# A change to a kernel

A Trainium2 kernel in raw Bass. Each change is traced through the code before it is run; then its result is given, and at the end why.

## The inputs

The reference program's inputs, by name, type and shape:

~~~text
x: float32 [32, 32, 512]
cond_128: float32 [32, 128]
fside_S_0: float32 [32]
L0_cond_weight: float32 [32, 8, 9]
L0_cond_c_weight: float32 [32, 128]
L0_ffn_w_gate: float32 [8, 170, 64]
L0_ffn_w_up: float32 [8, 170, 64]
L0_ffn_w_down: float32 [8, 64, 170]
L1_cond_W0: float32 [128, 128]
L1_cond_b0: float32 [128]
L1_cond_W1: float32 [128, 128]
L1_cond_b1: float32 [128]
L1_cond_W2: float32 [128, 8]
L1_cond_b2: float32 [8]
L1_cond_weight: float32 [8, 32, 32, 1]
L1_cond_bias_k: float32 [8, 32]
L1_ffn_gate_w: float32 [32, 512]
L1_ffn_expert_w: float32 [32, 512, 512]
L1_ffn_expert_b: float32 [32, 512]
~~~

## The kernel

This version passes the check below. Parts that the changes do not touch are left out, as marked.

~~~python
import concourse.bass as bass
from concourse import mybir
from contextlib import ExitStack
F32 = mybir.dt.float32
F32R = mybir.dt.float32r
BF16 = mybir.dt.bfloat16
I32 = mybir.dt.int32
U32 = mybir.dt.uint32
ALU = mybir.AluOpType
ACT = mybir.ActivationFunctionType
AX = mybir.AxisListType
P = 128
NB, CH, D = 32, 32, 512
TOK = NB * CH
NT = TOK // P
# ... lines 16 to 19 left out
OCT = 8
IN8, HID8, OUT8 = D // OCT, 170, D // OCT
OB = P // OCT
HC = -(-HID8 // OB)
HALF = TOK // 2
TPH = NT // 2
BW = HC * IN8
KC = 8
E = 32
DC = D // P
U = 8
NW = 2 * U
# ... lines 32 to 50 stand in the diff
    "nets": (("cond", NB), ("cwt", CH), ("w0", P), ("w1", P), ("w2", KC), ("b01", 2), ("rows", CH + KC)),
    "mix": (("perm", OCT * P // 2), ("wrep", CH * KC), ("bkr", KC)),
    "kept": (("cbf", CB_W // 2), ("gwt", DC * E), ("rec", NT * 2 * 4)),
}
NETS, MIX, KEPT = (sum(w for _, w in GROUPS[g]) for g in ("nets", "mix", "kept"))
def split(ap, group):
    out, at = [], 0
    for _, w in GROUPS[group]:
# ... lines 59 to 61 left out
def build_adaln_ffn(nc, a):
    ctx = ExitStack()
    with ctx:
# ... lines 65 to 67 left out
        r_tab = dram("r_tab", (2 * TOK, D), F32)
        r_tab_v = r_tab.rearrange("(p j k) d -> p j k d", j=NT, k=2)
        slots = dram("slots", ((CHUNKS + 1) * P * E, 4), I32)
        slots_v = slots.rearrange("(c p e) w -> c p e w", p=P, e=E)
# ... lines 72 to 77 left out
        def put(name, shape, dt, at):
            return nc.alloc_sbuf_tensor_at(name, shape, dt, offset=at)
        def own(name, shape, dt):
            n = 4 if dt != BF16 else 2
            for s in shape[1:]:
                n *= s
            return put(name, shape, dt, region(n))
        class Cursor:
            def __init__(self, at, size):
                self.at, self.end = at, at + size
            def put(self, name, shape, dt):
                n = 4 if dt != BF16 else 2
                for s in shape[1:]:
                    n *= s
                t = put(name, shape, dt, self.at)
                self.at += -(-n // 32) * 32
                assert self.at <= self.end, name
                return t
        MB = R * HC * P * 4
        YB = R * TOK * 4
# ... lines 98 to 135 left out
        prod = sw.put("prod", [P, CH, KC], F32)
        aggt = sw.put("aggt", [P, CH], F32)
        convt = put("convt", [P, 2, R, P], F32, r_yr)
        ex = Cursor(r_w, EARLY * DC * D * 4 + 2 * MB + 2 * YB + 2 * HC * HALF * 4 + HC * D * 4)
        wbuf = ex.put("wbuf", [P, NW, DC, D], F32)
# ... lines 141 to 147 stand in the diff
        cbf, gwt, rec = split(kept[:], "kept")
        cbf = cbf.bitcast(BF16)
        gwt = gwt.rearrange("p (c e) -> p c e", e=E)
# ... lines 151 to 158 stand in the diff
        attx = own("attx", [P, NT, KC], F32)
        aggb = own("aggb", [P, NT], F32)
        wsc = own("wsc", [P, 3], F32)
        thr = own("thr", [P, 3], F32)
        nthr = own("nthr", [P, 3], F32)
# ... lines 164 to 166 left out
        ix = own("ix", [P, 8], U32)
        oh = own("oh", [P, 2, E], F32)
        gap_th = own("gap_th", [P, 2], F32)
        gap, th = gap_th[:, 0:1], gap_th[:, 1:2]
        comb = own("comb", [P, NT, E], F32)
# ... lines 172 to 183 stand in the diff
        PG, PU = bank[2:4], bank[5:7]
        PD = (bank[4], bank[7])
        G, UU, DN = bank[0:2], bank[2:4], bank[5:7]
        BY, BT = bank[4], bank[7]
        EBB = (DN[0], G[1], UU[1], DN[1])
        XT, RS = bank[0:2], bank[2:4]
# ... lines 190 to 193 left out
        def sem(name):
            return ctx.enter_context(nc.semaphore(name))
        wc_in, cf_in, nets_in, mix_in, sel_in, kept_in, eb_in = (
            sem(s) for s in ("wc_in", "cf_in", "nets_in", "mix_in", "sel_in", "kept_in", "eb_in"))
        base_in = [sem(f"base_in{m}") for m in range(3)]
        XPG = (0, 1, 2, 4, 8)
# ... lines 200 to 206 stand in the diff
        att_mm, att_max, att_exp, att_done = (sem(s) for s in ("att_mm", "att_max", "att_exp", "att_done"))
        attx_mm, attx_done, mix_done = (sem(s) for s in ("attx_mm", "attx_done", "mix_done"))
        asum_done, scale_mm, thr_done, tern_done = (sem(s) for s in ("asum_done", "scale_mm", "thr_done", "tern_done"))
        pg_mm, pg_done, pu_mm, pu_done, pd_mm, pd_done = (sem(s) for s in ("pg_mm", "pg_done", "pu_mm", "pu_done", "pd_mm", "pd_done"))
        conv_mm, convt_done, y0hi_done, y0lo_done = (sem(s) for s in ("conv_mm", "convt_done", "y0hi_done", "y0lo_done"))
        g_mm, u_mm, silu_done, h_done, hhi_done, hlo_done = (sem(s) for s in ("g_mm", "u_mm", "silu_done", "h_done", "hhi_done", "hlo_done"))
        d_mm, acc_done = sem("d_mm"), sem("acc_done")
        y_mm, y_done, yt_mm, yt_done, lg_mm = (sem(s) for s in ("y_mm", "y_done", "yt_mm", "yt_done", "lg_mm"))
        y_stored = [sem(f"y_stored{i}") for i in range(2)]
        gap_done, th_done, choice_done, pos_mm, slots_done, combt_done, eb_mm, acc2_done = (
            sem(s) for s in ("gap_done", "th_done", "choice_done", "pos_mm", "slots_done", "combt_done", "eb_mm", "acc2_done"))
        recs_out = sem("recs_out")
# ... lines 219 to 236 stand in the diff
        def batches_by(i):
            return min(len(BATCHES), (i + 1) * len(BATCHES) // (TABLES - 1))
# ... lines 239 to 241 left out
        def _(sp):
# ... lines 243 to 250 left out
            sp.dma_start(kept[:], a["kept"]).then_inc(kept_in, 16)
            sp.dma_start(eb[:], a["eb"]).then_inc(eb_in, 16)
# ... lines 253 to 316 stand in the diff
        @block.gpsimd
        def _(pool):
            for g in range(NT):
                pool.wait_ge(y0hi_done, g + 1)
                nc.gpsimd.tensor_tensor(y0lo[:, :, P * g:P * (g + 1)], convt[:, g % 2], y0hi[:, :, P * g:P * (g + 1)].bitcast(F32), ALU.subtract).then_inc(y0lo_done, 1)
# ... lines 322 to 332 stand in the diff
                                            in_=rec[:, j, k], in_offset=None).then_inc(recs_out, 16)
# ... lines 334 to 372 stand in the diff
            act.dma_start(cf[:], a["cf"]).then_inc(cf_in, 16)
            for m in range(3):
# ... lines 375 to 377 left out
                nc.scalar.activation(mag[:], base[:, m], ACT.Abs, accum_out=asum[:, m:m + 1]).then_inc(asum_done, 1)
            for hm, bcol, h, hd in ((h1_mm, 0, h1, h1_done), (h2_mm, 1, h2, h2_done)):
                act.wait_ge(hm, 1)
                nc.scalar.activation(h[:], BY[:, NB * bcol:NB * (bcol + 1)], ACT.Gelu, bias=b01[:, bcol:bcol + 1]).then_inc(hd, 1)
                if bcol == 0:
                    act.wait_ge(cb_mm, 1)
                    for h_ in range(2):
                        nc.scalar.activation(cb[:].rearrange("p n c -> p (n c)")[:, 512 * h_:512 * (h_ + 1)], CBB[h_][:], ACT.Copy).then_inc(cb_done, 1)
            def conv_hi(g):
                act.wait_ge(convt_done, g + 1)
                nc.scalar.activation(y0hi[:, :, P * g:P * (g + 1)], convt[:, g % 2], ACT.Copy).then_inc(y0hi_done, 1)
# ... lines 389 to 394 left out
            def down_table(k):
                act.wait_ge(pd_mm, k + 1)
# ... lines 397 to 434 left out
            def combt_evac(half):
# ... lines 436 to 438 left out
                nc.scalar.activation(combT[:, TPH * half:TPH * (half + 1)].rearrange("e j t -> e (j t)"),
                                     (G[1], BY)[half][0:E, :], ACT.Copy).then_inc(combt_done, 1)
            def weight_tanh(j):
                act.wait_ge(gap_done, j + 1)
                nc.scalar.activation(th, gap, ACT.Tanh, scale=0.5).then_inc(th_done, 1)
            act.wait_ge(tern_done, 3)
            for half in range(2):
# ... lines 446 to 466 left out
                if half == 0:
                    weight_tanh(TPH - 2)
            combt_evac(0)
            weight_tanh(NT - 2)
            y_evac(NT - 1)
# ... lines 472 to 494 stand in the diff
            act.wait_ge(out_done, 16 * NT)
        @block.vector
        def _(dve):
            chain = [0]
            def link(*results):
                for ins in results:
                    chain[0] += 1
                    ins.then_inc(dve_chain, 1)
                dve.wait_ge(dve_chain, chain[0])
            dve.wait_ge(cf_in, 16)
            dve.wait_ge(ctx_mm, 1)
            nc.vector.tensor_tensor(diag[:], BT[0:NB, 0:CH].unsqueeze(1).to_broadcast([NB, NB, CH]),
                                    ident[0:NB, 0:NB].unsqueeze(2).to_broadcast([NB, NB, CH]), ALU.mult).then_inc(diag_done, 1)
            def scales(m0, m1):
                dve.wait_ge(scale_mm, min(m0 + 1, 2))
                link(nc.vector.tensor_scalar(wsc[:, m0:m1], BT[:, 32 + m0:32 + m1], 1.0 / (OCT * HID8 * IN8), None, ALU.mult))
                nc.vector.engine_nop().then_inc(thr_done, 1)
                link(nc.vector.tensor_scalar(thr[:, m0:m1], wsc[:, m0:m1], 0.5, None, ALU.mult),
                     nc.vector.tensor_scalar(nthr[:, m0:m1], wsc[:, m0:m1], -0.5, None, ALU.mult))
            def quantize(m):
                link(nc.vector.tensor_scalar(low[:], base[:, m], nthr[:, m:m + 1], None, ALU.is_lt))
                nc.vector.scalar_tensor_tensor(tern[:, m], base[:, m], thr[:, m:m + 1], low[:], ALU.is_gt, ALU.subtract).then_inc(tern_done, 1)
# ... lines 517 to 567 left out
            def hidden(n):
# ... lines 569 to 573 left out
                nc.vector.tensor_tensor(htmp[:, n % 2], UU[n % 2][:], stmp[:, n % 2], ALU.mult).then_inc(h_done, 1)
            def hid_lo(n):
                dve.wait_ge(hhi_done, n + 1)
                nc.vector.tensor_tensor(hlo[:, n % HC], htmp[:, n % 2], hhi[:, n % HC].bitcast(F32), ALU.subtract).then_inc(hlo_done, 1)
            def acc_evac(j):
                if j == 0:
                    dve.wait_ge(acc_in, 16)
                dve.wait_ge(d_mm, j + 1)
                nc.vector.scalar_tensor_tensor(acc[:, j], DN[j % 2][:], sud[:, 0:1], acc[:, j], ALU.mult, ALU.add).then_inc(acc_done, 1)
            def choose(j):
                dve.wait_ge(lg_mm, j + 1)
                link(nc.vector.max(mx[:], logit_bank(j)[:, 0:E]))
                nc.vector.tensor_tensor(gap, mx[:, 0:1], mx[:, 1:2], ALU.subtract).then_inc(gap_done, 1)
# ... lines 587 to 589 left out
                nc.vector.tensor_tensor(amat[:, j], oh[:, 0], oh[:, 1], ALU.add).then_inc(amat_done, 1)
            def weigh(j):
# ... lines 592 to 594 left out
                nc.vector.scalar_tensor_tensor(comb[:, j], oh[:, 1], rec[:, j, 1, 2:3].bitcast(F32), comb[:, j], ALU.mult, ALU.add).then_inc(choice_done, 1)
            def place(j):
                dve.wait_ge(pos_mm, j + 1)
                link(nc.vector.scalar_tensor_tensor(lg[:], position_bank(j)[:, E:2 * E], float(E), iota, ALU.mult, ALU.add))
                for k in range(2):
                    link(nc.vector.scalar_tensor_tensor(junk[:], iota, ix[:, k:k + 1], lg[:], ALU.is_equal, ALU.mult, accum_out=sidf[:, k:k + 1]))
                nc.vector.tensor_copy(sid[:, j], sidf[:]).then_inc(slots_done, 1)
                dve.wait_ge(slots_done, j + 1)
# ... lines 603 to 608 stand in the diff
                    n = half * HC + c
                    hidden(n)
# ... lines 611 to 614 left out
                    if half == 1:
# ... lines 616 to 618 left out
                            choose(TPH - 1)
                        if c == 6:
# ... lines 621 to 627 stand in the diff
                        choose(j - 2)
                        weigh(j - 2)
# ... lines 630 to 636 left out
            weigh(NT - 2)
            place(NT - 2)
# ... lines 639 to 710 stand in the diff
                nc.vector.tensor_tensor(acc[:, j], acc[:, j], parts[:, j, 1], ALU.add).then_inc(sum_done, 1)
        @block.tensor
        def _(pe):
            mm = nc.tensor.matmul
# ... lines 715 to 723 left out
            def table(k, m, banks, made, used):
# ... lines 725 to 729 left out
                v.then_inc(made, 1)
# ... lines 731 to 735 left out
            mm(BT[0:NB, 0:CH], ones[0:1, 0:NB], rows[0:1, 0:CH], start=False, stop=True).then_inc(ctx_mm, 1)
            mm(BY[:, 0:NB], w0s, cond, start=True, stop=True).then_inc(h1_mm, 1)
            for b in range(1, NPT):
                conv(0, b)
            def scale(m0, m1):
# ... lines 741 to 777 left out
            def hidden(n, half):
# ... lines 779 to 784 left out
                for banks, tab, used, made in ((G, mg, silu_done, g_mm), (UU, mu, h_done, u_mm)):
# ... lines 786 to 791 left out
                    v.then_inc(made, 1)
            def y(j):
# ... lines 794 to 796 left out
                mm(BY[:], bd[:, j], acc[:, j], start=True, stop=True).then_inc(y_mm, 1)
            def yt(j):
# ... lines 799 to 804 left out
            def logits(j):
# ... lines 806 to 813 left out
            def positions(j):
# ... lines 815 to 817 left out
                for t in range(j):
                    mm(position_bank(j)[:, E:2 * E], cbf[:, B_ONE:B_ONE + P], amat[:, t], start=(t == 0), stop=False)
                mm(position_bank(j)[:, E:2 * E], cbf[:, B_UP:B_UP + P], amat[:, j], start=(j == 0), stop=True).then_inc(pos_mm, 1)
            def bias(j):
                if j >= TPH:
# ... lines 823 to 829 stand in the diff
                        **({6: (positions, j - 2)} if t >= 2 else {})}
            def weights_across(half):
                pe.wait_ge(choice_done, (half + 1) * TPH)
                if half == 1:
# ... lines 834 to 837 left out
            def down(j):
                half, t = divmod(j, TPH)
                if j >= 2:
# ... lines 841 to 846 stand in the diff
                for c in range(HC):
                    if t == 0:
                        pe.wait_ge(hhi_done, half * HC + c + 1)
                        pe.wait_ge(hlo_done, half * HC + c + 1)
                    for part, h in enumerate((hhi, hlo)):
                        v = mm(DN[j % 2][:], h[:, c, P * t:P * (t + 1)], md[:, c], start=(c == 0 and part == 0), stop=(c == HC - 1 and part == 1))
                    if c == HC - 1:
                        v.then_inc(d_mm, 1)
# ... lines 855 to 857 left out
            for half in range(2):
# ... lines 859 to 870 left out
                pe.wait_ge(pd_done, OCT)
# ... lines 872 to 881 left out
            positions(NT - 1)
            weights_across(1)
            for j in range(2, TPH):
                bias(j)
# ... lines 886 to 943 stand in the diff
    x = i["x"]
    out = {}
    xp = np.zeros((R, CH, NB, QW), f)
# ... lines 947 to 990 left out
    S = np.zeros((OCT, OCT, OCT), f)
    S[0, 0, 0] = 1
    for n in range(1, OCT):
        S[0, n, n] = S[n, 0, n] = 1
        S[n, n, 0] = -1
# ... lines 996 to 1006 left out
    cf = np.zeros((P, CF_W), f)
    cf[:, C_ID:C_ID + P] = np.eye(P)
    cf[:, C_IO:C_IO + E] = np.arange(E)
    cf[:, C_MK:C_MK + NPT] = np.arange(P)[:, None] // CH == np.arange(NPT)
# ... lines 1011 to 1016 stand in the diff
    o["cbf"] = bf16_bits(cb)
    rec = np.zeros((P, NT, 2, 4), np.int32)
    tok = np.arange(TOK).reshape(NT, P).T
# ... lines 1020 to 1040 left out
~~~

## The check

Each version is built for the chip and then run in the instruction-level simulator with its race detector on. The run must end, and the outputs must be finite and agree with the reference within bounds. A version can fail by a data race, a semaphore race, a deadlock, NaN or inf, wrong values, a read of memory that it has not written, or a refusal by the build. The simulator fills memory that was never written with NaN and refuses most reads of bytes that still belong to an earlier tile. The race detector takes semaphore waits and drains, with what follows from them, as order. Queue order serves between TensorE's matmuls and transposes, except in the row-tile case below; on another engine it does not order a compute instruction's write after an earlier compute instruction's read, whatever the distance. It also counts as data races, when nothing orders them, two engines on one PSUM bank and 32-partition quadrant, reads included; two matmuls from different row tiles of one tiling mode into one bank and quadrant; and two Pool instructions in which different Q7 cores both read or both write the same 16 partitions, the cores being counted from each operand's start partition. A wait on an engine's compute instruction covers its earlier compute instructions. Most reads of SBUF or PSUM bytes last written under another tensor's name are refused, padding included.

## Change 1, to the kernel above

~~~diff
--- before.py
+++ after.py
@@ -32,19 +32,34 @@
 EARLY, MIDDLE = 3, 12
 LAG = 5
 XU = 2
-G0 = E // U
-PACE = 12
 CHUNKS = TOK // P
-XMAX = 16
-assert PACE >= U and G0 % 2 == 0 and 2 * TOK // P <= XMAX
+XMAX = 32
+assert 2 * TOK // P + E // 2 <= XMAX
 PADROW = 1 << 20
+NA, NQ, QUAD, PAIR = 16, 4, P // 4, P // 2
+FULL_A, EXTRA, FULL_B, PAIRS, QUADS = NQ, 1, NA - NQ, 4, 2
+TS = FULL_A + EXTRA + FULL_B + PAIRS + QUADS
+FIRST_B = FULL_A + EXTRA + FULL_B
+assert NA + 2 * PAIRS + 4 * QUADS == E and NA <= NW
+BIG = float(1 << 20)
+def groups(t):
+    if t == FULL_A:
+        return [(QUAD * q, QUAD, q, 1) for q in range(NQ)]
+    if t < FIRST_B:
+        return [(0, P, t - (t > FULL_A), 0)]
+    if t < FIRST_B + PAIRS:
+        return [(PAIR * q, PAIR, 2 * (t - FIRST_B) + q, 0) for q in range(2)]
+    return [(QUAD * q, QUAD, 2 * PAIRS + 4 * (t - FIRST_B - PAIRS) + q, 0) for q in range(4)]
+def released(b):
+    return max(t for t in range(FIRST_B) if any(g[2] == b for g in groups(t))) + 1
 C_ID = 0
 C_IO = C_ID + P
 C_MK = C_IO + E
 C_TRI = C_MK + NPT
 C_THR = C_TRI + E
 C_ONE = C_THR + CHUNKS
-CF_W = C_ONE + P
+C_PC = C_ONE + P
+CF_W = C_PC + 1
 B_UP, B_ONE = 0, P
 CB_W = 2 * P
 GROUPS = {
@@ -141,7 +156,15 @@
         yg = [ex.put(f"yg{i}", [P, D], F32) for i in range(U)]
         xT = [ex.put(f"xT{i}", [P, DC, P], F32) for i in range(2)]
         res = [ex.put(f"res{i}", [P, D], F32) for i in range(U)]
-        recs = ex.put("recs", [P, E + XU, 4], I32)
+        recs = ex.put("recs", [P, TS + XU, 4], I32)
+        counts = ex.put("counts", [E, 4], F32)
+        cnt, incl, excl, cap = (counts[:, i:i + 1] for i in range(4))
+        more = ex.put("more", [E, 1], F32)
+        before = ex.put("before", [E, XMAX], F32)
+        inside = ex.put("inside", [E, XMAX], F32)
+        lst = ex.put("lst", [1, 4 * XMAX + 1], F32)
+        todo = ex.put("todo", [1, 2 * XMAX + 1], I32)
+        order_b = ex.put("order_b", [1, E - NA], I32)
         parts = put("parts", [P, NT, 2, D], F32, r_w)
         cf = own("cf", [P, CF_W], F32)
         kept = own("kept", [P, KEPT], F32)
@@ -151,8 +174,6 @@
         rec = rec.bitcast(I32).rearrange("p (j k w) -> p j k w", k=2, w=4)
         eb = own("eb", [E, D], F32)
         bd = own("bd", [P, NT, P], F32)
-        src = own("src", [P, U], I32)
-        dst = own("dst", [P, U, 2], I32)
         amat = own("amat", [P, NT, E], BF16)
         att = own("att", [NB, KC], F32)
         sm = own("sm", [NB, 4], F32)
@@ -172,12 +193,14 @@
         junk = own("junk", [P, E], F32)
         sidf = own("sidf", [P, 2], F32)
         sid = own("sid", [P, NT, 2], I32)
-        counts = own("counts", [E, 2], F32)
-        cnt, incl = counts[:, 0:1], counts[:, 1:2]
-        more = own("more", [E, 1], F32)
-        before = own("before", [E, XMAX], F32)
-        lst = own("lst", [1, 2 * XMAX + 1 + XMAX], F32)
-        todo = own("todo", [1, 2 * XMAX + 1], I32)
+        keys = own("keys", [E, E], F32)
+        keyc = own("keyc", [E, 1], F32)
+        ranks = own("ranks", [E, 3], F32)
+        rank_a, rank_b, is_a = (ranks[:, i:i + 1] for i in range(3))
+        at_rank = own("at_rank", [E, E], F32)
+        below = own("below", [E, E], F32)
+        taken = own("taken", [E, E], F32)
+        order_a = own("order_a", [1, NA], I32)
         bank = [ctx.enter_context(nc.psum_tensor(f"bank{i}", [P, 512], F32)) for i in range(8)]
         CONV = bank[0:2]
         CBB = bank[2:4]
@@ -200,7 +223,7 @@
         xp_in = [sem(f"xp_in{g}") for g in range(len(XPG) - 1)]
         acc_in = sem("acc_in")
         pads_in = sem("pads_in")
-        w_in = [sem(f"w_in{u}") for u in range(U)]
+        w_in = [sem(f"w_in{b}") for b in range(NW)]
         dve_chain = sem("dve_chain")
         ctx_mm, diag_done, cb_mm, cb_done = (sem(s) for s in ("ctx_mm", "diag_done", "cb_mm", "cb_done"))
         h1_mm, h1_done, h2_mm, h2_done = (sem(s) for s in ("h1_mm", "h1_done", "h2_mm", "h2_done"))
@@ -219,18 +242,24 @@
         combt_mm, amat_done = sem("combt_mm"), sem("amat_done")
         cnt_mm, more_done, incl_mm, before_done, list_mm, todo_done = (
             sem(s) for s in ("cnt_mm", "more_done", "incl_mm", "before_done", "list_mm", "todo_done"))
-        recs_in, src_ready, dst_ready = sem("recs_in"), sem("src_ready"), sem("dst_ready")
+        RECS = (1, 2, FULL_A + EXTRA, FIRST_B, FIRST_B + PAIRS, TS)
+        recs_in = [sem(f"recs_in{g}") for g in range(len(RECS))]
+        hist_a_mm, rank_a_done, order_a_mm, order_a_done = (sem(s) for s in ("hist_a_mm", "rank_a_done", "order_a_mm", "order_a_done"))
+        rank_b_done, order_b_mm, order_b_done = (sem(s) for s in ("rank_b_done", "order_b_mm", "order_b_done"))
         further_in = [sem(f"further_in{u}") for u in range(XU)]
         yg_in = [sem(f"yg_in{b}") for b in range(U)]
         res_out = [sem(f"res_out{b}") for b in range(U)]
         part_in = [sem(f"part_in{j}") for j in range(NT)]
-        yg_zero, pool_steps = sem("yg_zero"), sem("pool_steps")
+        pool_steps = sem("pool_steps")
         xt_mm, xt_done, r_mm, res_done = (sem(s) for s in ("xt_mm", "xt_done", "r_mm", "res_done"))
         sum_done, out_done = sem("sum_done"), sem("out_done")
         ident = cf[:, C_ID:C_ID + P]
         iota = cf[:, C_IO:C_IO + E]
         bmask = cf[:, C_MK:C_MK + NPT]
         ones = cf[:, C_ONE:C_ONE + P]
+        def recs_group(t):
+            g = next(i for i, end in enumerate(RECS) if t < end)
+            return recs_in[g], 16 * sum(len(groups(i)) for i in range(RECS[g - 1] if g else 0, RECS[g]))
         block = ctx.enter_context(nc.Block())
         TABLES = 2 * OCT
         BATCHES = [(g, b) for g in range(2, NT) for b in range(NPT)]
@@ -253,64 +282,64 @@
             sp.dma_start(acc[:], a["x"].rearrange("(j p) d -> p j d", p=P)).then_inc(acc_in, 16)
             sp.dma_start(slots.rearrange("(c p e) w -> p c (e w)", p=P, e=E),
                          a["pads"].unsqueeze(1).to_broadcast([P, CHUNKS + 1, 4 * E])).then_inc(pads_in, 16)
-            def load_w(e, b, u):
-                sp.dma_start(wbuf[:, bass.ds(b, 1)].rearrange("p a c d -> p a (c d)"),
-                             a["w"][bass.ds(e, 1)].rearrange("a p c d -> p a (c d)")).then_inc(w_in[u], 16)
-            sp.wait_ge(pd_mm, OCT)
-            sp.wait_ge(mix_done, NT)
-            for t in range(EARLY):
-                load_w(t, t, t % U)
+            def load_w(e, b):
+                sp.dma_start(wbuf[:, b], a["w"][bass.ds(e, 1)].rearrange("a p c d -> p (a c) d")).then_inc(w_in[b], 16)
+            def chosen_a(r):
+                return sp.value_load(order_a[0:1, r:r + 1], min_val=0, max_val=E - 1)
+            def chosen_b(r):
+                return sp.value_load(order_b[0:1, r:r + 1], min_val=0, max_val=E - 1)
             def store_y(j):
                 sp.wait_ge(y_done, j + 1)
                 sp.dma_start(y_tab[P * j:P * (j + 1)], yv[:, j % 2]).then_inc(y_stored[j % 2], 16)
             for j in range(NT):
                 if j == TPH:
+                    sp.wait_ge(pd_mm, OCT)
+                    sp.wait_ge(mix_done, NT)
+                    sp.wait_ge(order_a_done, 1)
+                    for r in range(EARLY):
+                        load_w(chosen_a(r), r)
                     sp.wait_ge(u_mm, 2 * HC)
                     sp.wait_ge(g_mm, 2 * HC)
                 if TPH <= j < NT - 1:
-                    for t in range(EARLY, MIDDLE):
-                        if (t - EARLY) * (TPH - 1) // (MIDDLE - EARLY) == j - TPH:
-                            if t >= U:
-                                sp.wait_ge(w_in[t % U], 16)
-                            load_w(t, t, t % U)
+                    for r in range(EARLY, MIDDLE):
+                        if (r - EARLY) * (TPH - 1) // (MIDDLE - EARLY) == j - TPH:
+                            load_w(chosen_a(r), r)
                 store_y(j)
+            def load_recs(t, e, p0, w, c):
+                sp.dma_start(recs[p0:p0 + w, t], slots_v[c, 0:w, bass.ds(e, 1)].rearrange("p e w -> p (e w)")).then_inc(recs_group(t)[0], 16)
+            sp.wait_ge(d_mm, NT)
             sp.wait_ge(recs_out, 2 * NT * 16)
-            sp.dma_start(recs[:, 0:E], slots_v[0]).then_inc(recs_in, 16)
+            for t in range(FIRST_B):
+                for p0, w, r, c in groups(t):
+                    load_recs(t, chosen_a(r), p0, w, c)
             sp.wait_ge(yg_in[0], 16)
-            for t in range(MIDDLE, NW):
-                sp.wait_ge(r_mm, t - MIDDLE + 1)
-                sp.wait_ge(w_in[t % U], 16)
-                load_w(t, t, t % U)
+            for r in range(MIDDLE, NA):
+                load_w(chosen_a(r), r)
+            sp.wait_ge(order_b_done, 1)
+            for t in range(FIRST_B, TS):
+                for p0, w, r, c in groups(t):
+                    e = chosen_b(r)
+                    load_recs(t, e, p0, w, c)
+            for r in range(E - NA):
+                e = chosen_b(r)
+                sp.wait_ge(w_in[r], 16)
+                sp.wait_ge(r_mm, released(r))
+                load_w(e, r)
             def load_further(e, c, u):
-                sp.dma_start(recs[:, E + u], slots_v[bass.ds(c, 1), :, bass.ds(e, 1), :].rearrange("c p e w -> (c p) (e w)")).then_inc(further_in[u], 16)
+                sp.dma_start(recs[:, TS + u], slots_v[bass.ds(c, 1), :, bass.ds(e, 1), :].rearrange("c p e w -> (c p) (e w)")).then_inc(further_in[u], 16)
             sp.wait_ge(todo_done, 1)
-            bodies = sp.value_load(todo[0:1, 2 * XMAX:2 * XMAX + 1], min_val=0, max_val=XMAX // XU - 1)
-            further = []
-            for u in range(XU):
-                e = sp.value_load(todo[0:1, u:u + 1], min_val=0, max_val=E - 1)
-                c = sp.value_load(todo[0:1, XMAX + u:XMAX + u + 1], min_val=0, max_val=CHUNKS)
-                load_further(e, c, u)
-                further.append(e)
-            with sp.Fori(1, G0 - 1) as g:
-                for u in range(U):
-                    sp.wait_ge(r_mm, g * PACE + (u * PACE // U - PACE // 2))
-                    sp.wait_ge(w_in[u], g * 16 + 16)
-                    load_w(g * U + (U + u), (g + 1) % 2 * U + u, u)
-            for u in range(XU):
-                sp.wait_ge(r_mm, (G0 - 1) * PACE + u * PACE // U - PACE // 2)
-                sp.wait_ge(w_in[u], 16 * G0)
-                load_w(further[u], u, u)
+            bodies = sp.value_load(todo[0:1, 2 * XMAX:2 * XMAX + 1], min_val=0, max_val=XMAX // XU)
             with sp.If(bodies > 0):
                 with sp.Fori(1, bodies + 1) as g:
                     for u in range(XU):
-                        e = sp.value_load(todo[0:1, bass.ds(g * XU + u, 1)], min_val=0, max_val=E - 1)
-                        c = sp.value_load(todo[0:1, bass.ds(g * XU + (u + XMAX), 1)], min_val=0, max_val=CHUNKS)
-                        sp.wait_ge(dst_ready, g * XU + (E + u - XU + 1))
+                        e = sp.value_load(todo[0:1, bass.ds(g * XU + (u - XU), 1)], min_val=0, max_val=E - 1)
+                        c = sp.value_load(todo[0:1, bass.ds(g * XU + (u + XMAX - XU), 1)], min_val=0, max_val=CHUNKS)
+                        sp.wait_ge(res_out[u], g * 16 + 16 * (len(range(u, TS, U)) - 1))
                         load_further(e, c, u)
-                        sp.wait_ge(r_mm, g * XU + (E + u - XU + 1))
-                        load_w(e, u, u)
+                        sp.wait_ge(r_mm, g * XU + (TS + u - 2 * XU + 1))
+                        load_w(e, u)
             for b in range(U):
-                static = len(range(b, E + XU, U))
+                static = len(range(b, TS, U))
                 sp.wait_ge(res_out[b], bodies * 16 + 16 * static if b < XU else 16 * static)
             for j in range(NT):
                 sp.dma_start(parts[:, j], r_tab_v[:, j]).then_inc(part_in[j], 16)
@@ -322,11 +351,6 @@
             pool.wait_ge(pads_in, 16)
             pool.wait_ge(kept_in, 16)
             for j in range(NT):
-                if j == NT - 2:
-                    pool.wait_ge(d_mm, NT)
-                    for b in range(U):
-                        nc.gpsimd.memset(yg[b][:], 0.0).then_inc(yg_zero, 1)
-                    pool.wait_ge(yg_zero, U)
                 pool.wait_ge(slots_done, j + 1)
                 for k in range(2):
                     pool.indirect_dma_start(out=slots, out_offset=bass.IndirectOffsetOnAxis(ap=sid[:, j, k:k + 1], axis=0),
@@ -334,39 +358,38 @@
             for i in range(2):
                 pool.wait_ge(y_stored[i], NT // 2 * 16)
             last_token, last_row = pool.to_reg(TOK - 1), pool.to_reg(2 * TOK - 1)
-            def gather(t, b):
-                pool.wait_ge(src_ready, t + 1)
+            def gather(n, b, slot):
                 pool.sem_inc(pool_steps, 1)
                 pool.indirect_dma_start(out=yg[b][:], out_offset=None, in_=y_tab,
-                                        in_offset=bass.IndirectOffsetOnAxis(ap=src[:, b:b + 1].bitcast(U32), axis=0),
+                                        in_offset=bass.IndirectOffsetOnAxis(ap=recs[:, slot, 0:1].bitcast(U32), axis=0),
                                         bounds_check=last_token, oob_is_err=False).then_inc(yg_in[b], 16)
-            def scatter(t, b):
+            def scatter(t, b, slot):
                 pool.wait_ge(res_done, t + 1)
                 pool.sem_inc(pool_steps, 1)
-                pool.indirect_dma_start(out=r_tab, out_offset=bass.IndirectOffsetOnAxis(ap=dst[:, b, 0:1].bitcast(U32), axis=0),
+                pool.indirect_dma_start(out=r_tab, out_offset=bass.IndirectOffsetOnAxis(ap=recs[:, slot, 1:2].bitcast(U32), axis=0),
                                         in_=res[b][:], in_offset=None,
                                         bounds_check=last_row, oob_is_err=False).then_inc(res_out[b], 16)
-            for t in range(U):
-                gather(t, t)
+            pool.wait_ge(d_mm, NT)
+            for t in range(TS):
+                landed, count = recs_group(t)
+                pool.wait_ge(landed, count)
+                if t >= U:
+                    pool.wait_ge(xt_mm, t - U + 1)
+                gather(t, t % U, t)
                 if t >= LAG:
-                    scatter(t - LAG, t - LAG)
-            with pool.Fori(1, G0) as g:
-                for u in range(U):
-                    gather(g * U + u, u)
-                    scatter(g * U + (u - LAG), (u - LAG) % U)
-            for u in range(XU):
-                gather(E + u, u)
-                scatter(E + u - LAG, (u - LAG) % U)
-            for t in range(E + XU - LAG, E + XU):
-                scatter(t, t % U)
+                    scatter(t - LAG, (t - LAG) % U, t - LAG)
+            for t in range(TS - LAG, TS):
+                scatter(t, t % U, t)
             pool.wait_ge(todo_done, 1)
-            bodies = pool.value_load(todo[0:1, 2 * XMAX:2 * XMAX + 1], min_val=0, max_val=XMAX // XU - 1)
+            bodies = pool.value_load(todo[0:1, 2 * XMAX:2 * XMAX + 1], min_val=0, max_val=XMAX // XU)
             with pool.If(bodies > 0):
                 with pool.Fori(1, bodies + 1) as g:
                     for u in range(XU):
-                        gather(g * XU + (E + u), u)
+                        pool.wait_ge(further_in[u], g * 16)
+                        pool.wait_ge(xt_mm, g * XU + (TS + u - 2 * XU + 1))
+                        gather(g, u, TS + u)
                     for u in range(XU):
-                        scatter(g * XU + (E + u), u)
+                        scatter(g * XU + (TS + u - XU), u, TS + u)
         @block.scalar
         def _(act):
             act.dma_start(nets[:], a["nets"]).then_inc(nets_in, 16)
@@ -472,23 +495,23 @@
             yt_evac(NT - 1)
             weight_tanh(NT - 1)
             combt_evac(1)
-            def evac(t, b):
-                act.wait_ge(dst_ready, t + 1)
+            def evac(t, b, slot, bank_):
                 act.wait_ge(r_mm, t + 1)
-                nc.scalar.activation(res[b][:], RS[b % 2][:], ACT.Copy, scale=dst[:, b, 1:2].bitcast(F32)).then_inc(res_done, 1)
-            for t in range(U):
-                evac(t, t)
-            with act.Fori(1, G0) as g:
-                for u in range(U):
-                    evac(g * U + u, u)
-            for u in range(XU):
-                evac(E + u, u)
+                nc.scalar.activation(res[b][:], bank_[:], ACT.Copy, scale=recs[:, slot, 2:3].bitcast(F32)).then_inc(res_done, 1)
+            for t in range(TS):
+                landed, count = recs_group(t)
+                act.wait_ge(landed, count)
+                if t >= U:
+                    act.wait_ge(res_out[t % U], 16 * (t // U))
+                evac(t, t % U, t, RS[t % 2])
             act.wait_ge(todo_done, 1)
-            bodies = act.value_load(todo[0:1, 2 * XMAX:2 * XMAX + 1], min_val=0, max_val=XMAX // XU - 1)
+            bodies = act.value_load(todo[0:1, 2 * XMAX:2 * XMAX + 1], min_val=0, max_val=XMAX // XU)
             with act.If(bodies > 0):
                 with act.Fori(1, bodies + 1) as g:
                     for u in range(XU):
-                        evac(g * XU + (E + u), u)
+                        act.wait_ge(further_in[u], g * 16)
+                        act.wait_ge(res_out[u], g * 16 + 16 * (len(range(u, TS, U)) - 1))
+                        evac(g * XU + (TS + u - XU), u, TS + u, RS[(TS + u) % 2])
             for j in range(NT):
                 act.wait_ge(sum_done, j + 1)
                 act.dma_start(a["out"][P * j:P * (j + 1)], acc[:, j]).then_inc(out_done, 16)
@@ -603,6 +626,22 @@
             def add_bias(j):
                 dve.wait_ge(eb_mm, j + 1)
                 nc.vector.tensor_tensor(acc[:, j], acc[:, j], EBB[j % TPH][:], ALU.add).then_inc(acc2_done, 1)
+            def key(hist):
+                link(nc.vector.scalar_tensor_tensor(keys[:], hist, float(E), iota[0:E], ALU.mult, ALU.subtract))
+            def rank(into):
+                link(nc.vector.scalar_tensor_tensor(junk[0:E], keys[:], 1.0, ident[0:E, 0:E], ALU.mult, ALU.mult, accum_out=keyc[:]))
+                link(nc.vector.tensor_scalar(junk[0:E], keys[:], keyc[:], 0.0, ALU.is_gt, ALU.add, accum_out=into))
+            def rank_first():
+                dve.wait_ge(hist_a_mm, 1)
+                key(DN[1][0:E, 0:E])
+                rank(rank_a)
+                nc.vector.tensor_scalar(at_rank[:], iota[0:E], rank_a, None, ALU.is_equal).then_inc(rank_a_done, 1)
+                nc.vector.tensor_scalar(below[:], keys[:], keyc[:], None, ALU.is_lt).then_inc(rank_a_done, 1)
+            def order_first():
+                dve.wait_ge(order_a_mm, 1)
+                nc.vector.tensor_scalar(taken[:], DN[1][0:E, 3 * E:4 * E], float(NA), BIG, ALU.is_lt, ALU.mult).then_inc(dve_chain, 1)
+                chain[0] += 1
+                nc.vector.tensor_copy(order_a[:], DN[1][0:1, 2 * E:2 * E + NA]).then_inc(order_a_done, 1)
             dve.wait_ge(kept_in, 16)
             for half in range(2):
                 for c in range(HC):
@@ -621,7 +660,11 @@
                             weigh(TPH - 1)
                         if c == 8:
                             place(TPH - 1)
+                        if c == 9:
+                            rank_first()
                 hid_lo(half * HC + HC - 1)
+                if half == 1:
+                    order_first()
                 for t in range(TPH):
                     j = half * TPH + t
                     if t >= 2:
@@ -639,72 +682,63 @@
             choose(NT - 1)
             weigh(NT - 1)
             place(NT - 1)
-            for j in range(TPH):
+            for j in range(NT):
                 add_bias(j)
-            dve.wait_ge(recs_in, 16)
-            nc.vector.tensor_copy(src[:], recs[:, 0:U, 0]).then_inc(src_ready, U)
-            nc.vector.tensor_copy(dst[:], recs[:, 0:U, 1:3]).then_inc(dst_ready, U)
-            for j in range(TPH, NT):
-                add_bias(j)
-            def xt_evac(i, u, first=False):
+            def xt_evac(i, half_):
                 dve.wait_ge(xt_mm, i + 1)
-                if not first:
+                if not isinstance(i, int) or i >= 2:
                     dve.wait_ge(r_mm, i - 1)
-                nc.vector.tensor_copy(xT[u % 2][:].rearrange("p c t -> p (c t)"), XT[u % 2][:]).then_inc(xt_done, 1)
-            def take_src(r, u):
-                nc.vector.tensor_copy(src[:, u:u + 1], recs[:, bass.ds(r, 1), 0]).then_inc(src_ready, 1)
-            def take_dst(r, u, scattered=None):
-                if scattered is not None:
-                    dve.wait_ge(res_out[u], scattered)
-                nc.vector.tensor_copy(dst[:, u], recs[:, bass.ds(r, 1), 1:3].rearrange("p a w -> p (a w)")).then_inc(dst_ready, 1)
-            xt_evac(0, 0, True)
-            take_src(U, 0)
-            xt_evac(1, 1, True)
-            take_src(U + 1, 1)
+                nc.vector.tensor_copy(xT[half_][:].rearrange("p c t -> p (c t)"), XT[half_][:]).then_inc(xt_done, 1)
+            xt_evac(0, 0)
+            xt_evac(1, 1)
             dve.wait_ge(cnt_mm, 1)
-            link(nc.vector.tensor_copy(cnt, BY[0:E, 0:1]))
-            nc.vector.tensor_scalar(junk[0:E, 0:8], cf[0:E, C_THR:C_THR + 8], cnt, 0.0, ALU.is_lt, ALU.add, accum_out=more[:]).then_inc(more_done, 1)
+            link(nc.vector.scalar_tensor_tensor(junk[0:E], BY[0:E, 0:E], 1.0, ident[0:E, 0:E], ALU.mult, ALU.mult, accum_out=cnt))
+            key(BY[0:E, 0:E])
+            link(nc.vector.tensor_tensor(keys[:], keys[:], taken[:], ALU.subtract))
+            rank(rank_b)
+            nc.vector.tensor_scalar(at_rank[:], iota[0:E], rank_b, None, ALU.is_equal).then_inc(rank_b_done, 1)
+            link(nc.vector.tensor_scalar(is_a, rank_a, float(NA), None, ALU.is_lt))
+            link(nc.vector.tensor_scalar(cap, rank_a, float(NQ), float(QUAD), ALU.is_lt, ALU.mult))
+            link(nc.vector.scalar_tensor_tensor(cap, is_a, float(P - QUAD), cap, ALU.mult, ALU.add))
+            link(nc.vector.tensor_scalar(excl, rank_b, float(2 * PAIRS), float(PAIR - QUAD), ALU.is_lt, ALU.mult))
+            link(nc.vector.tensor_tensor(cap, cap, excl, ALU.add))
+            link(nc.vector.tensor_scalar(cap, cap, float(QUAD), None, ALU.add))
+            link(nc.vector.tensor_scalar(junk[0:E, 0:8], cf[0:E, C_THR:C_THR + 8], cnt, 0.0, ALU.is_lt, ALU.add, accum_out=more[:]))
+            link(nc.vector.tensor_tensor(more[:], more[:], is_a, ALU.subtract))
+            link(nc.vector.tensor_tensor(cap, cap, cnt, ALU.is_lt))
+            link(nc.vector.scalar_tensor_tensor(more[:], more[:], 1.0, cap, ALU.add, ALU.mult))
+            nc.vector.engine_nop().then_inc(more_done, 1)
+            dve.wait_ge(order_b_mm, 1)
+            nc.vector.tensor_copy(order_b[:], BY[0:1, 2 * E:2 * E + E - NA]).then_inc(order_b_done, 1)
             dve.wait_ge(incl_mm, 1)
-            link(nc.vector.tensor_copy(incl, BY[0:E, 0:1]))
-            nc.vector.tensor_scalar(before[:], iota[0:E, 0:XMAX], incl, None, ALU.is_ge).then_inc(before_done, 1)
+            link(nc.vector.tensor_copy(incl, BY[0:E, 4 * E:4 * E + 1]))
+            link(nc.vector.tensor_tensor(excl, incl, more[:], ALU.subtract),
+                 nc.vector.tensor_scalar(before[:], iota[0:E, 0:XMAX], incl, None, ALU.is_ge))
+            link(nc.vector.scalar_tensor_tensor(inside[:], iota[0:E, 0:XMAX], excl, before[:], ALU.is_ge, ALU.subtract))
+            nc.vector.engine_nop().then_inc(before_done, 1)
+            xt_evac(2, 0)
             dve.wait_ge(list_mm, 1)
-            ends = lst[:, 2 * XMAX + 1:]
-            link(nc.vector.tensor_copy(lst[:, 0:2 * XMAX + 1], BY[0:1, 0:2 * XMAX + 1]))
+            ends = lst[:, 3 * XMAX + 1:]
+            link(nc.vector.tensor_copy(lst[:, 0:3 * XMAX + 1], BY[0:1, 5 * E:5 * E + 3 * XMAX + 1]))
             link(nc.vector.tensor_scalar(ends, lst[:, 0:XMAX], float(E), None, ALU.is_ge))
             link(nc.vector.tensor_tensor(lst[:, 0:XMAX], lst[:, 0:XMAX], ends, ALU.subtract))
-            link(nc.vector.scalar_tensor_tensor(lst[:, XMAX:2 * XMAX], iota[0:1, 0:XMAX], 1.0, lst[:, XMAX:2 * XMAX], ALU.add, ALU.subtract))
+            link(nc.vector.tensor_tensor(lst[:, XMAX:2 * XMAX], iota[0:1, 0:XMAX], lst[:, XMAX:2 * XMAX], ALU.subtract))
+            link(nc.vector.tensor_tensor(lst[:, XMAX:2 * XMAX], lst[:, XMAX:2 * XMAX], lst[:, 2 * XMAX:3 * XMAX], ALU.add))
             link(nc.vector.scalar_tensor_tensor(junk[0:1, 0:XMAX], ends, float(CHUNKS), lst[:, XMAX:2 * XMAX], ALU.mult, ALU.max))
-            link(nc.vector.tensor_copy(lst[:, XMAX:2 * XMAX], junk[0:1, 0:XMAX]))
-            link(nc.vector.tensor_scalar(junk[0:1, 0:XMAX // XU - 1], cf[0:1, C_IO + XU:C_IO + XMAX:XU], lst[:, 2 * XMAX:2 * XMAX + 1], 0.0, ALU.is_lt, ALU.add,
+            link(nc.vector.tensor_scalar(lst[:, XMAX:2 * XMAX], junk[0:1, 0:XMAX], float(CHUNKS), None, ALU.min))
+            link(nc.vector.tensor_scalar(junk[0:1, 0:XMAX // XU], cf[0:1, C_IO:C_IO + XMAX:XU], lst[:, 3 * XMAX:3 * XMAX + 1], 0.0, ALU.is_lt, ALU.add,
                                          accum_out=lg[0:1, 0:1]))
             nc.vector.tensor_copy(todo[:, 2 * XMAX:2 * XMAX + 1], lg[0:1, 0:1]).then_inc(dve_chain, 1)
             chain[0] += 1
             link(nc.vector.tensor_copy(todo[:, 0:2 * XMAX], lst[:, 0:2 * XMAX]))
             nc.vector.engine_nop().then_inc(todo_done, 1)
-            for t in range(2, U):
-                xt_evac(t, t)
-                take_src(U + t, t)
-            with dve.Fori(1, G0 - 1) as g:
-                for u in range(U):
-                    xt_evac(g * U + u, u)
-                    take_src(g * U + (U + u), u)
-                    take_dst(g * U + u, u, g * 16)
-            for t in range(E - U, E + XU):
-                u = t % U
-                xt_evac(t, u)
-                if t + U < E + XU:
-                    dve.wait_ge(further_in[u], 16)
-                    take_src(t + U, u)
-                take_dst(t, u, 16 * (t // U))
-            bodies = dve.value_load(todo[0:1, 2 * XMAX:2 * XMAX + 1], min_val=0, max_val=XMAX // XU - 1)
+            for t in range(3, TS):
+                xt_evac(t, t % 2)
+            bodies = dve.value_load(todo[0:1, 2 * XMAX:2 * XMAX + 1], min_val=0, max_val=XMAX // XU)
             with dve.If(bodies > 0):
                 with dve.Fori(1, bodies + 1) as g:
                     for u in range(XU):
-                        dve.wait_ge(further_in[u], g * 16 + 16)
-                        take_src(E + u, u)
-                    for u in range(XU):
-                        xt_evac(g * XU + (E + u), u)
-                        take_dst(E + u, u, g * 16 + 16 * (E // U))
+                        xt_evac(g * XU + (TS + u - XU), (TS + u) % 2)
             for j in range(NT):
                 dve.wait_ge(part_in[j], 16)
                 link(nc.vector.tensor_tensor(acc[:, j], acc[:, j], parts[:, j, 0], ALU.add))
@@ -823,7 +857,17 @@
                     pe.wait_ge(acc2_done, j - TPH + 1)
                 mm(EBB[j % TPH][:], combT[:, j], eb[:], start=True, stop=True).then_inc(eb_mm, 1)
             L = TPH - 1
-            beside_hidden = {0: (y, L), 1: (positions, L - 1), 2: (yt, L), 4: (logits, L), 7: (positions, L)}
+            def hist(out, tiles, made):
+                for t in range(tiles):
+                    v = mm(out, cbf[:, B_ONE:B_ONE + E], amat[:, t], start=(t == 0), stop=(t == tiles - 1))
+                v.then_inc(made, 1)
+            def hist_first(j):
+                hist(DN[1][0:E, 0:E], TPH, hist_a_mm)
+            def order_first(j):
+                pe.wait_ge(rank_a_done, 2)
+                mm(DN[1][0:1, 2 * E:3 * E], cf[0:E, C_PC:C_PC + 1], at_rank[:], start=True, stop=True)
+                mm(DN[1][0:E, 3 * E:4 * E], ones[0:E, 0:E], below[:], start=True, stop=True).then_inc(order_a_mm, 1)
+            beside_hidden = {0: (y, L), 1: (positions, L - 1), 2: (yt, L), 4: (logits, L), 7: (positions, L), 8: (hist_first, L), 10: (order_first, L)}
             def beside_down(j):
                 t = j % TPH
                 return {**({1: (y, j - 1), 4: (yt, j - 1), 8: (logits, j - 1)} if t >= 1 else {}),
@@ -841,6 +885,8 @@
                     pe.wait_ge(acc_done, j - 1)
                 if j == TPH:
                     pe.wait_ge(slots_done, TPH)
+                if j == TPH + 1:
+                    pe.wait_ge(order_a_done, 1)
                 steps = beside_down(j)
                 if j == NT - 1:
                     steps[HC - 2] = (weights_across, 0)
@@ -886,58 +932,53 @@
             pe.wait_ge(combt_done, 2)
             for j in range(TPH, NT):
                 bias(j)
-            def transposes(t, n, b, first=False):
+            def transposes(t, n, b, half_):
                 pe.wait_ge(yg_in[b], n * 16)
-                if not first:
+                if not isinstance(t, int) or t >= 2:
                     pe.wait_ge(xt_done, t - 1)
                 for c in range(DC):
-                    v = nc.tensor.transpose(XT[b % 2][:, P * c:P * (c + 1)], yg[b][:, P * c:P * (c + 1)], ident)
+                    v = nc.tensor.transpose(XT[half_][:, P * c:P * (c + 1)], yg[b][:, P * c:P * (c + 1)], ident)
                 v.then_inc(xt_mm, 1)
-            def product(t, n, b, u, first=False):
+            def product(t, half_, parts_):
                 pe.wait_ge(xt_done, t + 1)
-                pe.wait_ge(w_in[u], n * 16)
-                if not first:
+                if not isinstance(t, int) or t >= 2:
                     pe.wait_ge(res_done, t - 1)
                 for c in range(DC):
-                    v = mm(RS[u % 2][:], xT[u % 2][:, c], wbuf[:, bass.ds(b, 1), c].rearrange("p a d -> p (a d)"), start=(c == 0), stop=(c == DC - 1))
+                    for p0, w, b, _ in parts_:
+                        v = mm(RS[half_][p0:p0 + w], xT[half_][:, c, p0:p0 + w], wbuf[:, b, c], start=(c == 0), stop=(c == DC - 1))
                 v.then_inc(r_mm, 1)
-            transposes(0, 1, 0, True)
+            def static_product(t):
+                for _, _, b, _ in groups(t):
+                    pe.wait_ge(w_in[b], 16 if t < FIRST_B else 32)
+                product(t, t % 2, groups(t))
+            transposes(0, 1, 0, 0)
             pe.wait_ge(acc2_done, NT)
-            for j in range(NT):
-                v = mm(BY[0:E, 0:1], amat[:, j], cbf[:, B_ONE:B_ONE + 1], start=(j == 0), stop=(j == NT - 1))
-            v.then_inc(cnt_mm, 1)
-            transposes(1, 1, 1, True)
-            product(0, 1, 0, 0, True)
+            hist(BY[0:E, 0:E], NT, cnt_mm)
+            transposes(1, 1, 1, 1)
+            static_product(0)
+            pe.wait_ge(rank_b_done, 1)
+            mm(BY[0:1, 2 * E:3 * E], cf[0:E, C_PC:C_PC + 1], at_rank[:], start=True, stop=True).then_inc(order_b_mm, 1)
             pe.wait_ge(more_done, 1)
-            mm(BY[0:E, 0:1], cf[0:E, C_TRI:C_TRI + E], more[:], start=True, stop=True).then_inc(incl_mm, 1)
+            mm(BY[0:E, 4 * E:4 * E + 1], cf[0:E, C_TRI:C_TRI + E], more[:], start=True, stop=True).then_inc(incl_mm, 1)
+            transposes(2, 1, 2, 0)
+            static_product(1)
             pe.wait_ge(before_done, 1)
-            mm(BY[0:1, 0:XMAX], ones[0:E, 0:1], before[:], start=True, stop=True)
-            mm(BY[0:1, XMAX:2 * XMAX], more[:], before[:], start=True, stop=True)
-            mm(BY[0:1, 2 * XMAX:2 * XMAX + 1], more[:], ones[0:E, 0:1], start=True, stop=True).then_inc(list_mm, 1)
-            for t in range(2, U):
-                transposes(t, 1, t)
-                product(t - 1, 1, t - 1, t - 1, t - 1 < 2)
-            transposes(U, 2, 0)
-            product(U - 1, 1, U - 1, U - 1)
-            with pe.Fori(1, G0) as g:
-                for u in range(U):
-                    if u < U - 1:
-                        transposes(g * U + (u + 1), g + 1, u + 1)
-                    else:
-                        transposes(g * U + U, g + 2, 0)
-                    product(g * U + u, g + 1, g % 2 * U + u, u)
-            for u in range(XU):
-                if u < XU - 1:
-                    transposes(E + u + 1, G0 + 1, u + 1)
-                product(E + u, G0 + 1, u, u)
+            for i, (left, right) in enumerate(((ones[0:E, 0:1], before[:]), (more[:], before[:]), (is_a, inside[:]), (more[:], ones[0:E, 0:1]))):
+                v = mm(BY[0:1, 5 * E + XMAX * i:5 * E + XMAX * i + (XMAX if i < 3 else 1)], left, right, start=True, stop=True)
+            v.then_inc(list_mm, 1)
+            for t in range(3, TS):
+                transposes(t, t // U + 1, t % U, t % 2)
+                static_product(t - 1)
+            static_product(TS - 1)
             pe.wait_ge(todo_done, 1)
-            bodies = pe.value_load(todo[0:1, 2 * XMAX:2 * XMAX + 1], min_val=0, max_val=XMAX // XU - 1)
+            bodies = pe.value_load(todo[0:1, 2 * XMAX:2 * XMAX + 1], min_val=0, max_val=XMAX // XU)
             with pe.If(bodies > 0):
                 with pe.Fori(1, bodies + 1) as g:
                     for u in range(XU):
-                        transposes(g * XU + (E + u), g + (G0 + 1), u)
+                        transposes(g * XU + (TS + u - XU), g + len(range(u, TS, U)), u, (TS + u) % 2)
                     for u in range(XU):
-                        product(g * XU + (E + u), g + (G0 + 1), u, u)
+                        pe.wait_ge(w_in[u], g * 16 + 32)
+                        product(g * XU + (TS + u - XU), (TS + u) % 2, [(0, P, u, 0)])
 def layouts(i):
     import numpy as np
     f = np.float32
@@ -1011,6 +1052,7 @@
     cf[0:E, C_TRI:C_TRI + E] = np.triu(np.ones((E, E)))
     cf[:, C_THR:C_THR + 8] = np.append(np.arange(1, CHUNKS) * P, 2 * TOK)
     cf[:, C_ONE:C_ONE + P] = 1
+    cf[:, C_PC] = np.arange(P)
     out["cf"] = cf
     cb = np.ones((P, CB_W), f)
     cb[:, B_UP:B_UP + P] = np.triu(np.ones((P, P)), 1)
~~~

### Trace

1. The hunks, in order.
   - Constants: G0 and PACE go. XMAX becomes 32; NA=16, TS=23, FIRST_B=17, `groups` and `released` arrive; C_PC widens cf.
   - `ex` region: recs becomes TS+XU slots; counts, more, before, inside, lst, todo and order_b are placed there.
   - Own tensors: src and dst go; keys, keyc, ranks, at_rank, below, taken and order_a arrive.
   - Semaphores: w_in per buffer, recs_in per group, rank and order semaphores; src_ready, dst_ready and yg_zero go.
   - SP: weights and records are loaded by ranked expert.
   - Pool: the yg memset goes; gather and scatter index recs directly.
   - ACT: evac scales from recs.
   - DVE: ranking in two phases, a list of further work, xt_evac.
   - PE: `hist`, `order_first`, products by column groups, BY (bank 4) at several column ranges.
   - layouts: the C_PC column.

2. Constants by hand. `groups(0..3)` gives ranks 0..3, chunk 0. `groups(4)` gives four 32-row groups, ranks 0..3, chunk 1. t=5..16 gives ranks 4..15. t=17..20 gives B ranks 0..7 in pairs; t=21, 22 gives 8..15 in quads. 16+8+8=32=E, and 16+16=32 meets XMAX. `released(0)`=5 and `released(15)`=17, one past the last use of each buffer.

3. Space in `ex`. wbuf 131072, yg 16384, xT 4096, res 16384, recs 416 and the small ones 32+32+128+128+544+288+64 give 169568. The region is 24576 + 2·MB + 2·YB + 45056 + 22528. R is in a left-out line; R=4 gives 169984 and holds the sum. Larger R holds more. The own tensors grow by about 32 bytes.

4. Weights. Does any load overwrite a buffer in use? `load_w(e, r)` for B waits `w_in[r]` 16 and `r_mm` released(r), so the A product is done. PE waits 16 for t<17 and 32 after. Further, g=1, u=0: `r_mm` ≥ 2+23+0-4+1=22, past t=17, the last reader of buffer 0. g=2: 24, the first further product. PE waits g·16+32=48 at g=1. Each load follows a consumed previous count, so the increments are ordered.

5. Records. SP waits `recs_out` 256 and `d_mm` 8 before loading. `recs_group(4)` covers t=2..4, 1+1+4=6 DMAs, 96. All 128 partitions of a slot are written by its groups. Further: `res_out[u]` ≥ g·16+32 before reloading slot TS+u; at g=2 this is 64, the first further scatter, which follows evac and gather. That reuse is ordered.

6. Column groups in `product`. `RS[half_][p0:p0+w]` takes outputs at 0/32/64/96 with K=128. The Trainium skill's PSUM page says first_mm clears bits only in the written quadrants, so four interleaved chains in one bank remain independent. Row tile is the same throughout.

7. First ranking, on DN[1] (bank 6). Hist at step 8 writes it; had acc_evac(3) finished reading? `y(L)` at step 0 multiplies `acc[:, 3]`; its wait stands in left-out lines 794 to 796. DVE waits `hist_a_mm`. PE's `order_first` waits `rank_a_done` 2, after every DVE read of the bank. DVE then waits `order_a_mm`, reads both ranges, and down(5), the next DN[1] writer, waits `order_a_done`. position_bank and logit_bank are in left-out lines; the `slots_done` wait stands at j==TPH, whose bank is DN[0]. Keys: `below[e, e']` summed over e is the rank of e', so taken marks ranks under 16.

8. The yg memset. Gathers skip tokens above last_token under `oob_is_err=False`, and yg overlays earlier tables. With the memset gone, a pad row that is out of bounds would leave stale bytes for `transposes`. Whether the pads name token PADROW or a valid one is in the left-out layout lines. The removed memset makes the question serious, but the printed lines do not decide it.

9. Second ranking, on BY (bank 4, quadrant 0). PE in order:
   - `hist(BY[0:E, 0:E], NT, cnt_mm)`;
   - after `rank_b_done` 1, `mm(BY[0:1, 2 * E:3 * E], ...)` with `order_b_mm`;
   - after `more_done` 1, `mm(BY[0:E, 4 * E:4 * E + 1], ...)` with `incl_mm`.

   DVE in order: wait `cnt_mm`, the two reads of `BY[0:E, 0:E]`, rank, `rank_b_done`, the cap and more arithmetic, `engine_nop().then_inc(more_done, 1)`, then `dve.wait_ge(order_b_mm, 1)`, then `tensor_copy(order_b[:], BY[0:1, 2 * E:2 * E + E - NA])`.

   The first order product is safe: DVE's reads of columns 0..31 precede `rank_b_done` on the link chain. Question: what orders the copy of columns 64..79 against PE's write of column 128?

10. The copy comes after `more_done` on DVE, so the wait on `more_done` cannot cover it. `order_b_done`, raised by the copy, is awaited only by SP. PE between `order_b_mm` and the column-128 matmul has only `pe.wait_ge(more_done, 1)`. DVE's only wait before the copy is `order_b_mm`, raised by the earlier matmul. From the moment `more_done` reads 1, the DVE read of partition 0 and the PE write of partitions 0..31 are both free to run, in one bank and one quadrant. Disjoint columns do not help: the Trainium skill's PSUM page says that two engines on one bank and quadrant collide even at different addresses, and the check counts this as a race.

11. The following exchanges on BY. DVE waits `incl_mm`, copies column 128, and raises `before_done` after linked work; PE waits it before the four list matmuls. DVE waits `list_mm` before reading columns 160..256, 97 wide, matching lst 0:97. `ends` is lst 97:129. These are ordered; only the copy of order_b stands outside.

12. Further work. A B expert above its cap restarts at chunk 0, so it would scatter rows again that its static pair or quad wrote. SP waits only `res_out[0]` and `[1]` first, not buffers 5 and 6 of t=21, 22. Whether an expert goes above its cap depends on the routing.

13. Weighing. Step 10 holds on every schedule, whatever the data, and needs no unseen line. Step 8 could stop the run earlier, but rests on the pad contents; step 12 rests on counts. The forecast is that the detector reports the PE write of BY against the DVE copy of order_b.

Verdict before the run: it fails with a data race (chance of passing: 6 in 100).

### Result

The version failed with a data race.

~~~text
PsumBankConflict: PSUM bank conflict (core 0): DVE READ(bank4) and the earlier PE WRITE(bank4) both use PSUM bank 4, partitions 0-31, and nothing orders them: the earlier instruction is PE instruction #842 and engine DVE is only synchronized with PE instructions through #841.
Prior Instruction I-3836 :  PE Matmult wait:S[more_done]>=1 out=[dt.float32@bank4_set+128:[[512, 32], [1, 1]]] in=[dt.float32@more_100_set:[[1, 32], [1, 1]], dt.float32@cf_107_set+164:[[333, 32], [1, 32]]] start_tensor_calc=True stop_tensor_calc=True tile_size=(32, 32) tile_position=(0, 0)  update:S[incl_mm]++1
Current Instruction I-2599 : DVE TensorCopy wait:S[order_b_mm]>=1 out=[dt.int32@order_b_105_set:[[16, 1], [1, 16]]] in=[dt.float32@bank4_set+64:[[512, 1], [1, 16]]]  update:S[order_b_done]++1
Prior Instruction Traceback:
  File
~~~

## Trying a fix

Step 10 found it: DVE reads columns 64 to 79 of `bank4` for `order_b`, synchronized only through PE #841, while #842 writes column 128 after `more_done`. PE needs `order_b_done` first. Step 12's static scatters to `r_tab` are awaited as well before the further ones, by Pool waits on `res_out`.

~~~diff
--- before.py
+++ after.py
@@ -384,4 +384,6 @@
             bodies = pool.value_load(todo[0:1, 2 * XMAX:2 * XMAX + 1], min_val=0, max_val=XMAX // XU)
             with pool.If(bodies > 0):
+                for b in range(U):
+                    pool.wait_ge(res_out[b], 16 * len(range(b, TS, U)))
                 with pool.Fori(1, bodies + 1) as g:
                     for u in range(XU):
@@ -960,4 +962,5 @@
             mm(BY[0:1, 2 * E:3 * E], cf[0:E, C_PC:C_PC + 1], at_rank[:], start=True, stop=True).then_inc(order_b_mm, 1)
             pe.wait_ge(more_done, 1)
+            pe.wait_ge(order_b_done, 1)
             mm(BY[0:E, 4 * E:4 * E + 1], cf[0:E, C_TRI:C_TRI + E], more[:], start=True, stop=True).then_inc(incl_mm, 1)
             transposes(2, 1, 2, 0)
~~~

The copy raises `order_b_done`, so the matmul into column 128 follows its read. DVE needs only `order_b_mm` for it, already issued by PE, so no cycle forms. The Pool waits count 48 for buffers 0 to 6 and 32 for buffer 7, all from scatters issued before them; further increments come after. The pad rows of step 8 and the unseen lines remain the risk, but the first transposes seem to have run without complaint. Chance of passing: 77 in 100.

The patched version passed the check.

The run confirms the two hunks together; no run tested the Pool hunk alone, and nothing was run on a chip. `pe.wait_ge(order_b_done, 1)` cures the reported conflict and gives up the overlap of the order_b copy with the column-128 matmul. The Pool waits order every static scatter before further ones, but also hold back the first further gathers, which do not need them.

## Why change 1 failed

The rule comes from the check and from the Trainium skill's PSUM page: two engines on one bank and quadrant with nothing to order them conflict, whatever the columns. Before the change, DVE's only read of the counts in BY was linked ahead of `more_done`, so the one wait covered it; the change put a read of another result in BY, the copy to `order_b`, behind that increment. A chip can be harmed too. The same page gives `PSUM_COLLISION`, status 1004 and wrong data for a PE write that overlaps a VectorE read. Whether the two overlap in time there is not run.

The trace in hindsight. Steps 9 and 10 decided it, and they hold. Step 10's "only wait before the copy is `order_b_mm`" is meant after `more_done`; `cnt_mm` is awaited earlier. Step 12 is short: "buffers 5 and 6 of t=21, 22" should be buffers 2 to 6 of t=18 to 22, whose own `res_out` is not awaited: only `res_out[0]` and `res_out[1]` are awaited there and t=17 sits in buffer 1. The patched version waits for all eight buffers, but whether the test's routing reaches that hazard is not printed, so no run shows that it was needed. Step 8 rested on left-out pad rows. The patched version has no memset either, so that doubt is settled for the simulator. Step 3's R and step 7's bank helpers are left out as well.

To carry over. When several small results share one PSUM bank and two engines take turns on it, check that each access by one engine is ordered, by a wait or by what follows from one, before or after every access by the other to that bank and quadrant, disjoint columns included.
